# A change to a kernel

A Trainium2 kernel in raw Bass. Each change is traced through the code before it is run; then its result is given, and at the end why.

## The inputs

From the reference program:

~~~python
kernel_name = 'mk_conv_preact_d2_conv_nchw192_r2_4ca40f'
~~~

The reference program's inputs, by name, type and shape:

~~~text
x: float32 [4, 96, 128, 128]
L0_conv_ln_w: float32 [96]
L0_conv_ln_b: float32 [96]
L0_conv_q_w: float32 [96, 96]
L0_conv_q_dw: float32 [96, 1, 3, 3]
L0_conv_kv_w: float32 [48, 96]
L0_conv_kv_dw: float32 [48, 1, 3, 3]
L0_conv_proj_w: float32 [96, 96]
L0_conv_temperature: float32 [8, 1, 1]
L1_conv_w1: float32 [96, 96, 1, 1]
L1_conv_w3: float32 [96, 96, 3, 3]
L1_conv_w5: float32 [96, 96, 5, 5]
L1_conv_wd: float32 [96, 96, 3, 3]
L1_conv_wf: float32 [96, 384, 1, 1]
~~~

## The kernel

This version passes the check below. Parts that the changes do not touch are left out, as marked.

~~~python
from contextlib import ExitStack
import concourse.bass as bass
from concourse import mybir
def build_program(nc, x, ln_w, ln_b, q_w, q_dw, kv_w, kv_dw, proj_w, temperature, w1, w3, w5, wd, wf, out):
    f32, f16, bf16, i32 = mybir.dt.float32, mybir.dt.float16, mybir.dt.bfloat16, mybir.dt.int32
    ALU = mybir.AluOpType
    ACT = mybir.ActivationFunctionType
    AX = mybir.AxisListType
    B, C, H, W = x.shape
    P = 128
    HEADS, GROUPS = 8, 32
    CG = C // GROUPS
    KV = kv_w.shape[0]
    KC = KV // 2
    HD = C // HEADS
    CO = C + KV
    QK = C + KC
    EPS = 1e-5
    BANK = 512
    AR = BANK // W
    AT = H // AR
    AD = 4
    NP = CO + C
    DC = 6
    DK = CO // DC
    DM = 3 * DC
    BW = 129
    GR = 8
    GS = H // GR
    VP = 32
    LR = 8
    LS = H // LR
    XL = LR * W // BANK
    UG = 4
    TAPS = 25
    YSCALE = 32.0
    WTOP = 2048.0
    OR = 3
    BPU = 4
    UR = OR * BPU
    UNITS = -(-H // UR)
    LASTB = -(-(H - (UNITS - 1) * UR) // OR)
    LASTR = H - (UNITS - 1) * UR
    HC = W // 2
    PC = HC + 2
    RW = 2 * PC
    NPT = 5
    PLAIN = NPT * RW
    BLK = PLAIN + NPT * PC
    PART = 2 * (RW + PC)
    PARTS = ((0, 2 * RW, PART), (PART, PART + 3 * RW, BLK))
    plain_at = lambda p: (p - 3) * RW if p > 2 else PART + p * RW
    sum_at = lambda p: 2 * RW + (p - 3) * PC if p > 2 else PART + 3 * RW + p * PC
    YR = UR + 2
    SLOTS = 2 * (BPU + 1)
    KIND_TAPS = (2, 3, 3)
    KIND_AT = (0, 2, 5)
    PLANE_AT = (None, 0, PC)
    POINTS = (4, 3, 1, 0, 2)
    SECOND = {0: 5, 1: 6, 3: 7, 4: 8}
    NRT = 9
    NLOW = NPT + 2 * NRT
    BANKS = ((0, 2, 4, 6, 0), (2, 4, 0, 6, 2))
    KCOL = 256
    unit_blocks = lambda u: LASTB if u == UNITS - 1 else BPU
    ctx = ExitStack()
    with ctx:
        def sb(name, shape, dt=f32):
            return ctx.enter_context(nc.sbuf_tensor(name, shape, dt))
        START = 4
        counted = []
        def sem(name):
            counted.append(ctx.enter_context(nc.semaphore(name)))
            return counted[-1]
        def plain_sem(name):
            return ctx.enter_context(nc.semaphore(name))
        X = sb("X", [C, H * W])
        WORK = CO * H
        region = sb("region", [P, 26478])
        Q = region[:, 0:WORK].rearrange("p (c h) -> p c h", c=CO)
# ... lines 81 to 87 left out
        FOLDED_AT = (2 * 8 * NRT + NLOW) * C // 2 - 5 * 5 * C
        folded = W32[:, FOLDED_AT:].rearrange("p (y n) -> p y n", y=5)
        proj = sb("proj", [C, NP])
        V = sb("V", [P, 3, 3 * CO])
# ... lines 92 to 101 left out
        ps = ctx.enter_context(nc.psum_tensor("ps", [P, 8, BANK], f32))
# ... lines 103 to 111 left out
        T = work[:, 1940:1940 + 2 * DM * BW].rearrange("p (i m x) -> p i m x", i=2, m=DM)
        vT = work[:, 1940:1940 + AT * P]
        S = work[:, 0:2 * GR * QK].rearrange("p (i r c) -> p i r c", i=2, r=GR)
        vs = work[:, 6040:6040 + 2 * GR * VP].rearrange("p (i r c) -> p i r c", i=2, r=GR)
        Qf = region[:, 0:WORK]
        RING = SLOTS * BLK
        ring = lambda k: region[:, k * RING // 2:(k + 1) * RING // 2].bitcast(f16).rearrange("p (s e) -> p s e", e=BLK)
        hi, hi2, lo = (ring(k) for k in range(3))
        LOW_AT = 3 * RING // 2
        CSUM_AT = LOW_AT + BPU * BLK // 2
        PLN_AT = CSUM_AT + BPU * NPT * PC
        Y2_AT = PLN_AT + BPU * PLAIN
        ACC_AT = Y2_AT + YR * RW
        OB_AT = ACC_AT + 3 * UR * HC
# ... lines 126 to 128 left out
        acc = f32at(ACC_AT, 3 * UR * HC).rearrange("p (i c n) -> p i c n", i=OR, c=3)
        LOWF_AT, PLNF_AT, Y2F_AT = LOW_AT, Y2_AT - 5 * PLAIN, ACC_AT
        YF = 5 * OR + 2
        assert LOWF_AT + 5 * BLK // 2 <= PLNF_AT and Y2F_AT + YF * RW <= OB_AT + UR * W
        def buffers(u):
            nb = 5 if u == 0 else unit_blocks(u)
            low_at, pln_at, y2_at, cs_at = (LOWF_AT, PLNF_AT, Y2F_AT, Y2F_AT) if u == 0 else (LOW_AT, PLN_AT, Y2_AT, CSUM_AT)
            low = region[0:C, low_at:low_at + nb * BLK // 2].bitcast(f16).rearrange("p (k e) -> p k e", e=BLK)
            pln = f32at(pln_at, nb * PLAIN).rearrange("p (k e) -> p k e", e=PLAIN)
            y2 = f32at(y2_at, (OR * nb + 2) * RW).rearrange("p (r e) -> p r e", e=RW)
            if u == 0:
                cs = [f32at(at, 5 * n * PC).rearrange("p (k e) -> p k e", k=5) for at, n in ((Y2F_AT + YF * RW, 2), (Y2F_AT, 3))]
            else:
                whole = f32at(cs_at, nb * NPT * PC).rearrange("p (k e) -> p k e", k=nb)
                cs = [whole[:, :, 3 * PC:], whole[:, :, 0:3 * PC], whole]
            return nb, low, pln, y2, cs
        def new_slots(u, i):
            return (0, 5) if u == 0 else (5 * i + 1, 5 * i + 1 + unit_blocks(u))
# ... lines 147 to 165 left out
        def col(i, n=C):
            return small[0:n, i:i + 1]
        LNW, LNB, TEMP, MEAN, VAR, MG, DEV, VG, RSTD, SA, SBI, AMAX, POW, WSC, OSC, DIAG, RN, NMX, DEN, RDEN, RES0 = range(21)
        GMAX, FMAX = 25, 26
        SUM, SQ, SHIFT, SPARE, MEAN2, NSH = 31, 32, 33, 34, 35, 36
        OSC_MHALF, OSC_MSIXTH, OSC_SIXTH, OSC_THIRD, OSC_THIRDS, OSC_HALF = range(37, 43)
        OSCS = ((OSC, 1.0), (OSC_MHALF, -0.5), (OSC_MSIXTH, -1.0 / 6), (OSC_SIXTH, 1.0 / 6), (OSC_THIRD, 1.0 / 3),
                (OSC_THIRDS, 2.0 / 3), (OSC_HALF, 0.5))
        def pair(name):
            return [sem(name + "0"), sem(name + "1")]
# ... lines 176 to 215 left out
        s_zero = sem("zero_rows")
        s_pl = sem("row_planes")
        s_eta = sem("neighbour_differences")
        s_h = sem("high_parts")
        s_l = sem("low_parts")
        s_ext = pair("parts_placed")
        s_extlo = pair("low_parts_placed")
        s_dup = pair("shared_block_copied")
        s_firstp = pair("first_unit_placed")
        s_firstlo = pair("first_unit_low_parts_placed")
        EXT, EXTLO, DUP, FIRSTP, FIRSTLO = 2 * 16, 8 * 16, 6 * 16, 2 * 16, 5 * 16
        NPLACES = 14
        s_cv = sem("convolved_point")
        s_t1 = sem("first_point_copied")
        s_acc = sem("output_steps")
        s_res = sem("residual_added")
        s_out = sem("output_written")
        NPL, NH, NL, NCV, NACC = 8, 8, 4, 5, 9
        s_wt = plain_sem("weights_placed")
        NLOADS = 13
        N_RES, N_AMAX, N_GMAX, N_WSC = 7, 8, 10, 14
        N_COPIES = 4
        N_TURNED = 3 * (3 + 2)
        N_SPLIT = 12 + NRT * 6 + 1
        NPOOL = 17
        N_MEAN, N_VG, N_AFF = 1, 4, 7
        N_PRE, N_PPRE = 7, 2
        N_DIAG, N_SCALED, N_NMX, N_ATT, N_MBLK = 4, 6, 9, 11, 12
        SETS = AT // 4
        N_MEAN2 = N_MBLK + 3
        N_VG2, N_AFF2 = N_MEAN2 + 6, N_MEAN2 + 9
        N_MEANN = N_AFF2 + 3
        N_VGN, N_AFFN = N_MEANN + 6, N_MEANN + 9
        NST, NPST = N_AFFN, 6
        block = ctx.enter_context(nc.Block())
        class Steps:
            def __init__(self, s, base=0):
                self.s, self.base, self.n = s, base, 0
            def done(self, ins):
                ins.then_inc(self.s, 1)
                self.n += 1
            def value(self):
                return self.base + self.n
        @block.sync
        def _(sync):
            loads = [
                (qw, q_w), (kvw, kv_w), (pw, proj_w),
# ... lines 263 to 277 left out
            for dst, src in loads:
                sync.dma_start(dst, src).then_inc(s_w, 16)
            assert len(loads) == NLOADS
            for m in range(LS):
                sync.dma_start(X[:, m * LR * W:(m + 1) * LR * W],
                               x[0:1, :, m * LR:(m + 1) * LR, :].rearrange("o c h w -> (o c) (h w)")).then_inc(s_first[m // UG], 16)
            def stage_rows(b, c, j, free):
                sync.wait_ge(s_ns, b * AT + free + START)
                sync.dma_start(stage[j], x[bass.ds((b + 1) % B, 1), :, c * AR:(c + 1) * AR, :]
                               .rearrange("o c h w -> (o c) (h w)")).then_inc(s_nl[j], 16)
            def place_weights():
                sync.wait_ge(s_split, N_SPLIT)
                places = [(wh[C:P], wh[0:32]), (wl[C:P], wh[32:64])]
                for q in range(2):
                    places.append((wp[32 * q:32 * q + 32, 0:NPT, :], wh[64:C, 0:NPT, q, :]))
                    places.append((wp[64 + 32 * q:96 + 32 * q, 0:2, :], wh[64:C, NPT:NPT + 2, q, :]))
                    places.append((wp[64 + 32 * q:96 + 32 * q, 3:5, :], wh[64:C, NPT + 2:NPT + 4, q, :]))
                for ck in (1, 2):
                    at = NPT + NRT * (ck - 1)
                    for q in range(3):
                        places.append((wp[32 * q:32 * q + 32, at:at + NRT, :], wh[64:C, :, KIND_AT[ck] + q, :]))
                for dst, src in places:
                    sync.dma_start(dst, src).then_inc(s_wt, 16)
                assert len(places) == NPLACES
            def place_groups(signal, dst, low, at, m, k, part):
                x, z, end = PARTS[part]
                last = z - x
                sync.dma_start(dst[64:96, :, x:z - 2], low[64:96, :, x + 2:z]).then_inc(signal, 16)
                sync.dma_start(lo[64:96, at:at + m, z:end], low[64:96, k:k + m, z:end]).then_inc(signal, 16)
                sync.dma_start(lo[96:P, at:at + m, z:end - 1], low[64:96, k:k + m, z + 1:end]).then_inc(signal, 16)
            def place_first(b, part):
                low = buffers(0)[1]
                x, end = PARTS[part][0], PARTS[part][2]
                signal = s_firstp[part]
                sync.wait_ge(s_l, b * UNITS * NL + 2 * part + 2 + START)
                sync.dma_start(hi[C:P, 0:5, x:end], low[0:32, :, x:end]).then_inc(signal, 16)
                sync.dma_start(hi2[C:P, 0:5, x:end], low[32:64, :, x:end]).then_inc(signal, 16)
                sync.dma_start(lo[0:32, 0:5, x:end], low[64:96, :, x:end]).then_inc(s_firstlo[part], 16)
                sync.dma_start(lo[32:64, 0:5, x:end - 1], low[64:96, :, x + 1:end]).then_inc(s_firstlo[part], 16)
                place_groups(s_firstlo[part], lo[:, 0:5], low, 0, BPU, 1, part)
            def place_low(b, u):
                i = u % 2
                nb, low = buffers(u)[0:2]
                a, e = new_slots(u, i)
                flat = lambda t: t.rearrange("p s e -> p (s e)")
                sync.wait_ge(s_l, (b * UNITS + u + 1) * NL + START)
                sync.dma_start(flat(hi[C:P, a:e]), flat(low[0:32])).then_inc(s_ext[i], 16)
                sync.dma_start(flat(hi2[C:P, a:e]), flat(low[32:64])).then_inc(s_ext[i], 16)
                sync.dma_start(flat(lo[0:32, a:e]), flat(low[64:96])).then_inc(s_extlo[i], 16)
                sync.dma_start(flat(lo[32:64, a:e])[:, 0:nb * BLK - 1], flat(low[64:96])[:, 1:nb * BLK]).then_inc(s_extlo[i], 16)
                for part in range(2):
                    place_groups(s_extlo[i], lo[:, a:e], low, 5 * i, nb, 0, part)
            def write_out(b, u):
                r = LASTR if u == UNITS - 1 else UR
                rows = slice(u * UR, u * UR + r)
                sync.wait_ge(s_res, b * UNITS + u + 1 + START)
                sync.dma_start(out[bass.ds(b, 1), :, rows, :].rearrange("o c h w -> (o c) (h w)"), ob[:, 0:r * W]).then_inc(s_out, 16)
                with sync.If(b < B - 1):
                    sync.dma_start(X[:, u * UR * W:(u * UR + r) * W],
                                   x[bass.ds((b + 1) % B, 1), :, rows, :].rearrange("o c h w -> (o c) (h w)")) \
                        .then_inc(s_xlast if u == UNITS - 1 else s_x, 16)
            with sync.Fori(0, B) as b:
                sync.wait_ge(s_q, (b + 1) * AT + START)
                for c in range(AT):
                    stage_rows(b, c, c % 3, c - 2)
                with sync.If(b < 1):
                    place_weights()
                place_first(b, 0)
                place_first(b, 1)
                place_low(b, 1)
                for u in range(UNITS):
                    if u + 2 < UNITS:
                        place_low(b, u + 2)
                    write_out(b, u)
            sync.wait_ge(s_out, B * UNITS * 16 + START)
        @block.gpsimd
        def _(pool):
            n = [0]
            def link(ins):
                n[0] += 1
                ins.then_inc(s_pool0, 1)
                pool.wait_ge(s_pool0, n[0])
# ... lines 360 to 404 left out
                def step(ins):
                    split.done(ins)
                    pool.wait_ge(s_split, split.value())
                pool.wait_ge(s_fold, N_COPIES + 5)
                h = [folded[:, y].rearrange("p (x c) -> p x c", x=5) for y in range(5)]
                def add(a, b_):
                    step(pool.tensor_tensor(wrow, a, b_, ALU.add))
                    return wrow
                def take(a, b_):
                    step(pool.tensor_tensor(wrow, a, b_, ALU.subtract))
                    return wrow
                def columns(rt, row):
                    pairs = row[:, 0:4].rearrange("p (k x) c -> p k x c", x=2)
                    odd, even = pairs[:, :, 1], pairs[:, :, 0]
                    step(pool.tensor_copy(fast[:, 0:2], odd))
                    step(pool.tensor_copy(fast[:, 2:8:5], row[:, 0:5:4]))
                    step(pool.tensor_tensor(fast[:, 3:5], row[:, 2:5:2], odd, ALU.subtract))
                    step(pool.tensor_tensor(fast[:, 5:7], even, odd, ALU.subtract))
                    step(pool.tensor_copy(wh[0:C, rt], fast))
                    step(pool.tensor_tensor(wl[0:C, rt], fast, wh[0:C, rt], ALU.subtract))
# ... lines 425 to 450 left out
                def residual(u, r):
                    pool.wait_ge(s_acc, (b * UNITS + u + 1) * NACC + START)
                    pool.tensor_tensor(ob[:, 0:r * W], ob[:, 0:r * W], X[:, bass.ds(u * UR * W, r * W)], ALU.add).then_inc(s_res, 1)
                def differences(u, whole):
                    n = b * UNITS + u
                    nb, _, pln, y2, _ = buffers(whole)
                    rows = y2.rearrange("p r e -> p (r e)")
                    at = lambda r: rows[:, r * RW:r * RW + nb * OR * RW].rearrange("p (k e) -> p k e", k=nb)[:, :, 0:2 * RW]
                    pool.wait_ge(s_h, n * NH + START)
                    pool.wait_ge(s_l, n * NL + START)
                    pool.wait_ge(s_y2, n + 1 + START)
                    pool.tensor_tensor(pln[:, :, 3 * RW:PLAIN], at(2), at(1), ALU.subtract).then_inc(s_eta, 1)
# ... lines 463 to 474 left out
        def _(pe):
# ... lines 476 to 510 left out
            pe.wait_ge(s_fold, N_COPIES + 5)
            def keep_warm(bank, count):
                for _ in range(count):
                    mm(ps[:, bank, 0:P], ident[:], ident[:], start=True, stop=True)
            def group_mean(st, moment, ready, at):
                pe.wait_ge(s_st, ready + START)
                st.done(mm(ps[0:C, 7, at:at + 1], gmean[:], col(moment), start=True, stop=True))
            NEXT_AT = 500
# ... lines 519 to 525 left out
            with pe.Fori(0, B) as b:
                st = Steps(s_pst, N_PPRE + b * NPST)
                sv = N_PRE + b * NST
                pe.wait_ge(s_acc, b * UNITS * NACC + START)
                keep_warm(0, 2)
                with pe.Fori(0, AT // AD) as t4:
                    for i in range(AD):
# ... lines 533 to 535 left out
                        for r in range(AR):
                            last = mm(ps[:, 2 * i + r // 2, r % 2 * 256:r % 2 * 256 + NP], y1[:, i, r * W:(r + 1) * W],
                                      proj[:], start=True, stop=True)
                        last.then_inc(s_pa, 1)
                pe.wait_ge(s_pq, b * AT + AT - AD + 1 + START)
                keep_warm(0, 27)
# ... lines 542 to 581 left out
                for k in range(SETS):
                    for j in range(AR):
                        if k >= 2:
                            pe.wait_ge(s_x1, (b * SETS + k - 2) * AR + j + 1 + START)
                        mm(ps[0:C, 4 * (k % 2) + j, :], mblk[VP * j:VP * (j + 1), :],
                           vT[VP * j:VP * (j + 1), k * BANK:(k + 1) * BANK], start=True, stop=True).then_inc(s_o, 1)
                pe.wait_ge(s_x1, (b * SETS + SETS - 1) * AR + START)
                keep_warm(0, 22)
                group_mean(st, MEAN2, sv + N_MEAN2, 0)
                keep_warm(0, 4)
                group_mean(st, VG, sv + N_VG2, 0)
                keep_warm(0, 64)
                def unit(u, i, k2, first, blocks, between):
                    n = b * UNITS + u
                    at = 5 * i
                    for g, p in enumerate(POINTS):
                        bank = BANKS[i][g]
                        if g == 0:
                            if first:
                                pe.wait_ge(s_wt, NPLACES * 16)
                                pe.wait_ge(s_h, n * NH + 4 + START)
                                pe.wait_ge(s_firstp[0], (b + 1) * FIRSTP + START)
                            else:
                                pe.wait_ge(s_dup[1 - i], (b * 5 + k2 + i) * DUP + START)
                                pe.wait_ge(s_h, (n + 1) * NH + START)
                                pe.wait_ge(s_ext[i], (b * 5 + k2 + i) * EXT + START)
                            pe.wait_ge(s_acc, (n - 1) * NACC + 5 + START)
                        elif g == 1 + i:
                            pe.wait_ge(s_acc, (n - 1) * NACC + 7 + START)
                        elif g == 4:
                            pe.wait_ge(s_t1, n + 1 + START)
                        if first and g == 2:
                            pe.wait_ge(s_h, n * NH + 8 + START)
                            pe.wait_ge(s_firstp[1], (b + 1) * FIRSTP + START)
                        split, late = first and g in (0, 2), []
                        for c, ck in enumerate((1, 2, 0)):
                            o = ps[0:C, bank:bank + 2, :].rearrange("p b n -> p (b n)")[:, ck * KCOL:ck * KCOL + blocks * HC]
                            def window(t, rows, second, x):
                                a = (sum_at(p) if ck == 0 else plain_at(p) + PLANE_AT[ck]) + x
                                return t[0:rows, at + second:at + second + blocks, a:a + HC]
# ... lines 622 to 632 left out
                                for rt, second in rts:
                                    steps.append((wp[0:96, NPT + NRT * (ck - 1) + rt, :], window(lo, 96, second, 0)))
                            if split and ck == 0:
                                pe.wait_ge(s_firstlo[g // 2], (b + 1) * FIRSTLO + START)
                                for at_, w, src in late:
                                    mm(at_, w, src, start=False, stop=True, skip_group_check=True)
                            for k, (w, src) in enumerate(steps):
                                if split and ck > 0 and k >= n_high:
                                    late.append((o, w, src))
                                    continue
                                if g == 0 and c == 0 and k == n_high and not first:
                                    pe.wait_ge(s_extlo[i], (b * 5 + k2 + i) * EXTLO + START)
                                last = mm(o, w, src, start=k == 0, stop=k == len(steps) - 1, skip_group_check=split and ck > 0)
                        last.then_inc(s_cv, 1)
                        if g in between:
                            between[g]()
                def next_mean():
                    pe.wait_ge(s_acc, (b * UNITS + UNITS - 2) * NACC + 7 + START)
                    group_mean(st, MEAN, sv + N_MEANN, NEXT_AT)
                unit(0, 0, 0, True, BPU, {})
# ... lines 653 to 657 left out
                unit(UNITS - 1, 0, k2 + 1, False, LASTB,
                     {0: next_mean, 1: lambda: group_mean(st, VG, sv + N_VGN, NEXT_AT),
                      2: lambda: pe.wait_ge(s_sqrt, b * 3 + 4 + START)})
                assert st.n == NPST
        @block.scalar
        def _(act):
# ... lines 664 to 674 left out
            NEXT_AT = 500
            def deviation(products, at):
                act.wait_ge(s_pst, products + START)
                act.activation(col(RSTD), ps[0:C, 7, at:at + 1], ACT.Sqrt, bias=epsc[0:C]).then_inc(s_sqrt, 1)
            deviation(N_PPRE, 0)
            with act.Fori(0, B) as b:
# ... lines 681 to 683 left out
                def normed(t, i):
                    act.wait_ge(s_pa, b * AT + t + 1 - AD + START)
                    act.activation(y1[:, i, :], X[:, bass.ds(t * BANK, BANK)], ACT.Identity,
                                   bias=col(SBI), scale=col(SA)).then_inc(s_y1, 1)
                def squares(t, i):
                    act.wait_ge(s_pa, b * AT + t + 1 + START)
                    act.wait_ge(s_vr, b * AT + t - 1 + START)
                    act.activation(sq[:, i % 2], ps[:, 2 * i:2 * i + 2, :].rearrange("p b (r c) -> p (b r) c", r=2)[:, :, CO:NP],
                                   ACT.Square, scale=float(C) ** -0.5).then_inc(s_sq, 1)
                def deviations(t, i):
                    act.wait_ge(s_vr, b * AT + t + 1 + START)
                    act.activation(sd[:, i, :], vr[:, i, :], ACT.Sqrt, bias=epsc[:]).then_inc(s_sd, 1)
# ... lines 696 to 698 left out
                def quad(t4):
                    for i in range(AD):
                        squares(t4 * AD + i, i)
                        normed(t4 * AD + AD + i, i)
                        deviations(t4 * AD + i, i)
# ... lines 704 to 710 left out
                def evict(k2, i):
                    act.wait_ge(s_dw, b * DK + k2 * 2 + i + 1 + START)
                    act.activation(Q[:, bass.ds((k2 * 2 + i) * DC, DC), :].rearrange("p (k c) h -> p k (c h)", k=2),
                                   ps[:, 4 + 2 * i:6 + 2 * i, 0:3 * H], ACT.Copy).then_inc(s_qd, 1)
                def next_sums(c, j, loads, first=False):
                    act.wait_ge(s_nl[j], loads * 16 + START)
                    total = act.activation(ps[0:C, j, :], stage[j], ACT.Copy, accum_out=nsums[:, bass.ds(c, 1)])
                    if first:
                        total.then_inc(s_nsh, 1)
                        act.wait_ge(s_nsh, b * 2 + 1 + START)
                        act.activation(col(NSH), nsums[:, 0:1], ACT.Copy, scale=-1.0 / BANK).then_inc(s_nsh, 1)
                        act.wait_ge(s_nsh, b * 2 + 2 + START)
                    act.wait_ge(s_ns, b * AT + c + START)
                    act.activation(ps[0:C, 3, :], stage[j], ACT.Square, bias=col(NSH),
                                   accum_out=nsums[:, bass.ds(AT + c, 1)]).then_inc(s_ns, 1)
                def pair_of(k2, count, first=False):
                    evict(k2, 0)
                    for j in range(count):
                        if j == 1:
                            evict(k2, 1)
                        next_sums(k2 * 3 + j, j, b * (11 if j < 2 else 10) + k2 + 1, first and j == 0)
                    if count < 2:
                        evict(k2, 1)
# ... lines 734 to 763 left out
                FIRST_ACT = 9
                def rows_normed(u, whole):
                    y2 = buffers(whole)[3]
                    first, r = (0, FIRST_ACT) if whole == 0 else (u * UR + 1, YR if whole < UNITS - 1 else LASTR - 1)
                    src = X[:, 0:r * W] if whole == 0 else X[:, bass.ds(first * W, r * W)]
                    y2 = y2[:, 2:2 + r] if whole == 0 else y2[:, 0:r]
                    act.activation(y2.rearrange("p r (c j) -> p r c j", c=2)[:, :, :, 1:1 + HC],
                                   src.rearrange("p (r j c) -> p r c j", j=HC, c=2),
                                   ACT.Identity, bias=col(SBI), scale=col(SA)).then_inc(s_y2, 1)
                def highs(u, i, whole, midway=None):
                    n = b * UNITS + u
                    nb, _, pln, _, cs = buffers(whole)
                    a, e = new_slots(whole, i)
                    def copied(part):
                        x, z, end = PARTS[part]
                        act.wait_ge(s_h, n * NH + 4 * part + 2 + START)
                        act.activation(hi2[0:C, a:e, x:z], hi[0:C, a:e, x:z], ACT.Copy).then_inc(s_h, 1)
                        act.activation(hi2[0:C, a:e, z:end], hi[0:C, a:e, z:end], ACT.Copy).then_inc(s_h, 1)
                    def plain(dst, part):
                        x, z, end = PARTS[part]
                        src = pln[:, :, 3 * RW:PLAIN] if part == 0 else pln[:, :, 0:3 * RW]
                        act.activation(dst[0:C, a:e, x:z], src, ACT.Copy).then_inc(s_h, 1)
                    def sums(dst, part):
                        x, z, end = PARTS[part]
                        src = cs[part]
                        act.activation(dst[0:C, a:e, z:end], src, ACT.Copy).then_inc(s_h, 1)
                    if whole == 0:
                        for part in range(2):
                            act.wait_ge(s_pl, n * NPL + (3, 7)[part] + START)
                            plain(hi, part)
                            act.wait_ge(s_pl, n * NPL + (4, 8)[part] + START)
                            sums(hi, part)
                            if part:
                                midway()
                            copied(part)
                    else:
                        act.wait_ge(s_pl, n * NPL + 6 + START)
                        plain(hi, 1)
                        plain(hi, 0)
                        act.wait_ge(s_pl, n * NPL + 8 + START)
                        for dst in (hi, hi2):
                            if dst is hi2:
                                if midway:
                                    midway()
                                plain(hi2, 1)
                                plain(hi2, 0)
                            sums(dst, 0)
                            sums(dst, 1)
                def copy_shared(u, i, k2, first):
                    n = b * UNITS + u
                    at, to = 5 * i + BPU, 5 * (1 - i)
                    if first:
                        act.wait_ge(s_h, (n + 1) * NH + START)
                        for part in range(2):
                            act.wait_ge(s_firstp[part], (b + 1) * FIRSTP + START)
                            act.wait_ge(s_firstlo[part], (b + 1) * FIRSTLO + START)
                    else:
                        act.wait_ge(s_ext[i], (b * 5 + k2 + i) * EXT + START)
                        act.wait_ge(s_extlo[i], (b * 5 + k2 + i) * EXTLO + START)
                    act.wait_ge(s_cv, n * NCV + START)
                    for t, rows, x, end in ((hi, slice(0, P), 0, BLK), (hi2, slice(0, P), 0, BLK),
                                            (lo, slice(0, 64), 0, PART - 1), (lo, slice(0, 64), PART, BLK - 1),
                                            (lo, slice(64, 96), 0, 2 * RW - 2), (lo, slice(64, 96), PART, PART + 3 * RW - 2)):
                        act.dma_start(t[rows, to, x:end], t[rows, at, x:end]).then_inc(s_dup[i], 16)
                def first_point(u, i, blocks):
                    n = b * UNITS + u
                    bank = BANKS[i][0]
                    act.wait_ge(s_cv, n * NCV + 1 + START)
                    act.wait_ge(s_acc, n * NACC + START)
                    act.activation(acc[:, 1, :, 0:blocks * HC],
                                   ps[0:C, bank:bank + 2, :].rearrange("p b n -> p (b n)")[:, 0:3 * KCOL]
                                   .rearrange("p (c n) -> p c n", c=3)[:, :, 0:blocks * HC],
                                   ACT.Copy, scale=col(OSC_MHALF)).then_inc(s_t1, 1)
                def window(m, i, k2, whole):
                    n = b * UNITS + m
                    if whole > 1:
                        act.wait_ge(s_pl, n * NPL + 6 + START)
                    if whole > 1:
                        rows_normed(m + 1, whole)
                    act.wait_ge(s_cv, n * NCV + START)
                    if whole > 1:
                        act.wait_ge(s_dup[1 - i], (b * 5 + k2 + i) * DUP + START)
                    if whole == 1:
                        highs(m + 1, 1 - i, whole, lambda: first_point(m, i, BPU))
                    else:
                        highs(m + 1, 1 - i, whole)
                    copy_shared(m, i, k2, whole == 1)
                    if whole > 1:
                        first_point(m, i, BPU)
                act.wait_ge(s_st, sv + N_AFF2 + START)
                rows_normed(0, 0)
                highs(0, 0, 0, lambda: rows_normed(1, 1))
                window(0, 0, 0, 1)
                with act.Fori(0, (UNITS - 3) // 2) as k2:
                    window(k2 * 2 + 1, 1, k2, 2)
                    window(k2 * 2 + 2, 0, k2 + 1, 2)
# ... lines 860 to 863 left out
        def _(dve):
            v = nc.vector
            setup = Steps(s_dv)
            def link(steps, ins):
                steps.done(ins)
                dve.wait_ge(steps.s, steps.value())
# ... lines 870 to 879 left out
            def statistics(m):
                for k in range(XL):
                    v.bn_stats(stats[:, bass.ds(m * XL + k, 1), :].rearrange("p o s -> p (o s)"),
                               X[:, bass.ds((m * XL + k) * BANK, BANK)]).then_inc(s_bn, 1)
            def first_statistics(k):
                dve.wait_ge(s_first[k], UG * 16)
                with dve.Fori(k * UG, (k + 1) * UG) as m:
                    statistics(m)
# ... lines 888 to 909 left out
            NEXT_AT = 500
            def spread_of(st, pst, mean, spread, at):
                dve.wait_ge(s_pst, pst + 1 + START)
                link(st, v.tensor_copy(col(MG), ps[0:C, 7, at:at + 1]))
                link(st, v.tensor_tensor(col(DEV), col(mean), col(MG), ALU.subtract))
                link(st, v.scalar_tensor_tensor(col(VG), col(DEV), col(DEV), col(VAR), ALU.mult, spread))
            def affine(st, root, scale):
                dve.wait_ge(s_sqrt, root + START)
                link(st, v.reciprocal(col(RSTD), col(RSTD)))
                link(st, v.tensor_scalar(col(SA), col(RSTD), scale, None, ALU.mult))
                st.done(v.scalar_tensor_tensor(col(SBI), col(MG), -1.0, col(SA), ALU.mult, ALU.mult))
            def moments(st, source, mean, shift):
                link(st, v.tensor_reduce(col(SUM), source[:, 0:AT], AX.X, ALU.add))
                link(st, v.tensor_scalar(col(SHIFT), col(SUM), -1.0 / (H * W) if shift == MEAN else 1.0 / (H * W), col(shift),
                                         ALU.mult, ALU.add))
                link(st, v.tensor_scalar(col(mean), col(SUM), 1.0 / (H * W), None, ALU.mult))
            def squares_of(st, source):
                link(st, v.tensor_reduce(col(SQ), source[:, AT:], AX.X, ALU.add))
                link(st, v.tensor_scalar(col(VAR), col(SQ), 1.0 / (H * W), None, ALU.mult))
                link(st, v.scalar_tensor_tensor(col(VAR), col(SHIFT), col(SHIFT), col(VAR), ALU.mult, ALU.subtract))
# ... lines 930 to 936 left out
            with dve.Fori(0, B) as b:
# ... lines 938 to 940 left out
                def variances(t, i):
                    dve.wait_ge(s_sq, b * AT + t + 1 + START)
                    v.tensor_reduce(vr[:, i, :], sq[:, i % 2], AX.X, ALU.add).then_inc(s_vr, 1)
                def scaled(t, i):
                    n = b * AT + t
                    dve.wait_ge(s_sd, n + 1 + START)
                    v.reciprocal(rr[:, i, :], sd[:, i, :]).then_inc(s_rr, 1)
                    dve.wait_ge(s_rr, n + 1 + START)
                    dve.wait_ge(s_q, n - 1 + START)
                    v.tensor_tensor(pq[:, i % 2], ps[:, 2 * i:2 * i + 2, :].rearrange("p b (r c) -> p (b r) c", r=2)[:, :, 0:CO],
                                    rr[:, i, :].unsqueeze(2).broadcast_to([P, AR, CO]), ALU.mult).then_inc(s_pq, 1)
# ... lines 952 to 1024 left out
                def planes(u, whole):
# ... lines 1026 to 1029 left out
                    at = lambda r, count: rows[:, r * RW:r * RW + nb * OR * RW].rearrange("p (k e) -> p k e", k=nb)[:, :, 0:count * RW]
                    done = lambda k: dve.wait_ge(s_pl, n * NPL + k + START)
                    dve.wait_ge(s_l, n * NL + START)
                    dve.wait_ge(s_y2, n + 1 + START)
                    if whole == 0:
                        dve.wait_ge(s_y2v, b + 1 + START)
                    if whole == 1:
                        dve.wait_ge(s_h, (n - 1) * NH + 6 + START)
                    if whole > 1:
                        dve.wait_ge(s_eta, b * (UNITS - 2) + u - 1 + START)
                    flat = pln.rearrange("p k e -> p (k e)").rearrange("p (q e) -> p q e", e=RW)
                    def wide(steps=1):
                        v.tensor_tensor(pln[:, :, 0:3 * RW], at(2, 3), at(0, 3), ALU.subtract).then_inc(s_pl, steps)
                    def narrow():
                        v.tensor_tensor(pln[:, :, 3 * RW:PLAIN], at(2, 2), at(1, 2), ALU.subtract).then_inc(s_pl, 1)
                    def point_0_and_inf():
                        v.scalar_tensor_tensor(slot(0), slot(0), -2.0, slot(1), ALU.mult, ALU.add).then_inc(s_pl, 1)
                        v.scalar_tensor_tensor(slot(2), slot(1), -2.0, slot(2), ALU.mult, ALU.add).then_inc(s_pl, 1)
                    def points_1():
                        v.scalar_tensor_tensor(slot(3), slot(3), -2.0, slot(4), ALU.mult, ALU.add).then_inc(s_pl, 1)
                        v.scalar_tensor_tensor(slot(4), at(1, 1), -2.0, slot(4), ALU.mult, ALU.add).then_inc(s_pl, 1)
                    def column_sums(part):
                        p0, p1 = ((3, 5), (0, 3))[part]
                        pairs = pln[:, :, p0 * RW:p1 * RW].rearrange("p k (q e) -> p k q e", e=RW)
                        v.tensor_tensor(cs[part].rearrange("p k (q j) -> p k q j", j=PC),
                                        pairs[:, :, :, PC:RW], pairs[:, :, :, 1:1 + PC], ALU.add).then_inc(s_pl, 1)
# ... lines 1056 to 1069 left out
                    else:
                        if whole == 1:
                            narrow()
                        wide(1 if whole == 1 else 2)
                        if whole == 1:
                            done(1)
                        points_1()
                        done(2)
                        point_0_and_inf()
                        done(6)
                        if whole == 1:
                            for part in range(2):
                                dve.wait_ge(s_firstp[part], (b + 1) * FIRSTP + START)
                                dve.wait_ge(s_firstlo[part], (b + 1) * FIRSTLO + START)
                        v.tensor_tensor(cs[2].rearrange("p k (q j) -> p (k q) j", j=PC), flat[:, :, PC:RW], flat[:, :, 1:1 + PC],
                                        ALU.add).then_inc(s_pl, 2)
                def lows(u, i, k2, whole, part=None):
# ... lines 1087 to 1089 left out
                    if whole > 1:
                        dve.wait_ge(s_ext[1 - i], (b * 5 + k2) * EXT + START)
                        dve.wait_ge(s_extlo[1 - i], (b * 5 + k2) * EXTLO + START)
                    def low_of(x, end, src):
                        v.tensor_tensor(low[:, :, x:end], src, hi[0:C, a:e, x:end], ALU.subtract).then_inc(s_l, 1)
                    def plain(part, high):
                        x, z, end = PARTS[part]
                        dve.wait_ge(s_h, n * NH + high + START)
                        low_of(x, z, pln[:, :, 3 * RW:PLAIN] if part == 0 else pln[:, :, 0:3 * RW])
                    def sums(part, high):
                        x, z, end = PARTS[part]
                        dve.wait_ge(s_h, n * NH + high + START)
                        low_of(z, end, cs[part])
                    if whole == 0:
                        plain(part, 4 * part + 1)
                        dve.wait_ge(s_pl, n * NPL + 4 * part + 4 + START)
                        sums(part, 4 * part + 2)
                    else:
                        plain(1, 1)
                        plain(0, 2)
                        dve.wait_ge(s_pl, (n + 1) * NPL + START)
                        sums(0, 3)
                        sums(1, 4)
                def product(i, g, blocks):
                    bank = BANKS[i][g]
                    return ps[0:C, bank:bank + 2, :].rearrange("p b n -> p (b n)")[:, 0:3 * KCOL] \
                        .rearrange("p (c n) -> p c n", c=3)[:, :, 0:blocks * HC]
                def first_rows(u, i, blocks):
                    n = b * UNITS + u
                    row = lambda r: acc[:, r, :, 0:blocks * HC]
                    step = lambda dst, g, factor, src: v.scalar_tensor_tensor(
                        row(dst), product(i, g, blocks), col(factor), row(src), ALU.mult, ALU.add).then_inc(s_acc, 1)
                    dve.wait_ge(s_t1, n + 1 + START)
                    dve.wait_ge(s_cv, n * NCV + 2 + START)
                    step(2, 1, OSC_MSIXTH, 1)
                    step(1, 1, OSC_SIXTH, 1)
                    dve.wait_ge(s_cv, n * NCV + 3 + START)
                    dve.wait_ge(s_acc, n * NACC + 1 + START)
                    step(0, 2, OSC_SIXTH, 2)
                    dve.wait_ge(s_acc, n * NACC + 2 + START)
                    step(1, 2, OSC_THIRD, 1)
                    step(2, 2, OSC_THIRDS, 2)
                def last_rows(u, i, blocks):
                    n = b * UNITS + u
                    row = lambda r: acc[:, r, :, 0:blocks * HC]
                    step = lambda dst, g, factor: v.scalar_tensor_tensor(
                        row(dst), product(i, g, blocks), col(factor), row(dst), ALU.mult, ALU.add).then_inc(s_acc, 1)
                    dve.wait_ge(s_cv, n * NCV + 4 + START)
                    dve.wait_ge(s_acc, n * NACC + 5 + START)
                    step(0, 3, OSC_HALF)
                    dve.wait_ge(s_cv, n * NCV + 5 + START)
                    step(2, 4, OSC)
                def outputs(u, blocks):
                    n = b * UNITS + u
                    grid = ob.rearrange("p (k i j c) -> p c i k j", i=OR, j=HC, c=2)[:, :, :, 0:blocks]
                    kind = lambda c: acc[:, :, c, 0:blocks * HC].rearrange("p i (k j) -> p i k j", j=HC)
                    dve.wait_ge(s_acc, n * NACC + 7 + START)
                    dve.wait_ge(s_out, n * 16 + START)
                    for c in range(2):
                        v.tensor_tensor(grid[:, c], kind(1 + c), kind(0), ALU.add).then_inc(s_acc, 1)
                def window(m, i, k2, whole):
                    planes(m + 1, whole)
                    last_rows(m - 1, 1 - i, BPU)
                    lows(m + 1, 1 - i, k2 + i, whole)
                    outputs(m - 1, BPU)
                    first_rows(m, i, BPU)
                FIRST_ACT = 9
# ... lines 1157 to 1180 left out
_INS = ['x', 'L0_conv_ln_w', 'L0_conv_ln_b', 'L0_conv_q_w', 'L0_conv_q_dw', 'L0_conv_kv_w', 'L0_conv_kv_dw',
        'L0_conv_proj_w', 'L0_conv_temperature', 'L1_conv_w1', 'L1_conv_w3', 'L1_conv_w5', 'L1_conv_wd', 'L1_conv_wf']
def kernel(**inputs):
# ... lines 1184 to 1189 left out
    for name in _INS:
        a = _np.ascontiguousarray(inputs[name])
        arrays[f"in_{name}_dram"] = a
        args.append(nc.dram_tensor(f"in_{name}_dram", a.shape, _mybir.dt.from_np(a.dtype), kind="ExternalInput").ap())
    shape = inputs['x'].shape
    args.append(nc.dram_tensor("out_0_dram", shape, _mybir.dt.float32, kind="ExternalOutput").ap())
# ... lines 1196 to 1199 left out
~~~

## The check

Each version is built for the chip and then run in the instruction-level simulator with its race detector on. The run must end, and the outputs must be finite and agree with the reference within bounds. A version can fail by a data race, a semaphore race, a deadlock, NaN or inf, wrong values, a read of memory that it has not written, or a refusal by the build. The simulator fills memory that was never written with NaN and refuses most reads of bytes that still belong to an earlier tile.

## Change 1, to the kernel above

~~~diff
--- before.py
+++ after.py
@@ -60,14 +60,14 @@
     SECOND = {0: 5, 1: 6, 3: 7, 4: 8}
     NRT = 9
     NLOW = NPT + 2 * NRT
-    BANKS = ((0, 2, 4, 6, 0), (2, 4, 0, 6, 2))
+    BANKS = ((0, 4, 2, 6, 0), (2, 4, 0, 6, 2))
     KCOL = 256
     unit_blocks = lambda u: LASTB if u == UNITS - 1 else BPU
     ctx = ExitStack()
     with ctx:
         def sb(name, shape, dt=f32):
             return ctx.enter_context(nc.sbuf_tensor(name, shape, dt))
-        START = 4
+        START = 8
         counted = []
         def sem(name):
             counted.append(ctx.enter_context(nc.semaphore(name)))
@@ -230,7 +230,7 @@
         s_acc = sem("output_steps")
         s_res = sem("residual_added")
         s_out = sem("output_written")
-        NPL, NH, NL, NCV, NACC = 8, 8, 4, 5, 9
+        NPL, NH, NL, NCV, NACC = 8, 8, 4, 5, 11
         s_wt = plain_sem("weights_placed")
         NLOADS = 13
         N_RES, N_AMAX, N_GMAX, N_WSC = 7, 8, 10, 14
@@ -256,6 +256,24 @@
                 self.n += 1
             def value(self):
                 return self.base + self.n
+        def place_groups(queue, signal, dst, low, at, m, k, part):
+            x, z, end = PARTS[part]
+            last = z - x
+            queue.dma_start(dst[64:96, :, x:z - 2], low[64:96, :, x + 2:z]).then_inc(signal, 16)
+            queue.dma_start(lo[64:96, at:at + m, z:end], low[64:96, k:k + m, z:end]).then_inc(signal, 16)
+            queue.dma_start(lo[96:P, at:at + m, z:end - 1], low[64:96, k:k + m, z + 1:end]).then_inc(signal, 16)
+        def place_first(queue, b, part, tiles=True, groups=True):
+            low = buffers(0)[1]
+            x, end = PARTS[part][0], PARTS[part][2]
+            signal = s_firstp[part]
+            queue.wait_ge(s_l, b * UNITS * NL + 2 * part + 2 + START)
+            if tiles:
+                queue.dma_start(hi[C:P, 0:5, x:end], low[0:32, :, x:end]).then_inc(signal, 16)
+                queue.dma_start(hi2[C:P, 0:5, x:end], low[32:64, :, x:end]).then_inc(signal, 16)
+                queue.dma_start(lo[0:32, 0:5, x:end], low[64:96, :, x:end]).then_inc(s_firstlo[part], 16)
+                queue.dma_start(lo[32:64, 0:5, x:end - 1], low[64:96, :, x + 1:end]).then_inc(s_firstlo[part], 16)
+            if groups:
+                place_groups(queue, s_firstlo[part], lo[:, 0:5], low, 0, BPU, 1, part)
         @block.sync
         def _(sync):
             loads = [
@@ -299,22 +317,6 @@
                 for dst, src in places:
                     sync.dma_start(dst, src).then_inc(s_wt, 16)
                 assert len(places) == NPLACES
-            def place_groups(signal, dst, low, at, m, k, part):
-                x, z, end = PARTS[part]
-                last = z - x
-                sync.dma_start(dst[64:96, :, x:z - 2], low[64:96, :, x + 2:z]).then_inc(signal, 16)
-                sync.dma_start(lo[64:96, at:at + m, z:end], low[64:96, k:k + m, z:end]).then_inc(signal, 16)
-                sync.dma_start(lo[96:P, at:at + m, z:end - 1], low[64:96, k:k + m, z + 1:end]).then_inc(signal, 16)
-            def place_first(b, part):
-                low = buffers(0)[1]
-                x, end = PARTS[part][0], PARTS[part][2]
-                signal = s_firstp[part]
-                sync.wait_ge(s_l, b * UNITS * NL + 2 * part + 2 + START)
-                sync.dma_start(hi[C:P, 0:5, x:end], low[0:32, :, x:end]).then_inc(signal, 16)
-                sync.dma_start(hi2[C:P, 0:5, x:end], low[32:64, :, x:end]).then_inc(signal, 16)
-                sync.dma_start(lo[0:32, 0:5, x:end], low[64:96, :, x:end]).then_inc(s_firstlo[part], 16)
-                sync.dma_start(lo[32:64, 0:5, x:end - 1], low[64:96, :, x + 1:end]).then_inc(s_firstlo[part], 16)
-                place_groups(s_firstlo[part], lo[:, 0:5], low, 0, BPU, 1, part)
             def place_low(b, u):
                 i = u % 2
                 nb, low = buffers(u)[0:2]
@@ -326,7 +328,7 @@
                 sync.dma_start(flat(lo[0:32, a:e]), flat(low[64:96])).then_inc(s_extlo[i], 16)
                 sync.dma_start(flat(lo[32:64, a:e])[:, 0:nb * BLK - 1], flat(low[64:96])[:, 1:nb * BLK]).then_inc(s_extlo[i], 16)
                 for part in range(2):
-                    place_groups(s_extlo[i], lo[:, a:e], low, 5 * i, nb, 0, part)
+                    place_groups(sync, s_extlo[i], lo[:, a:e], low, 5 * i, nb, 0, part)
             def write_out(b, u):
                 r = LASTR if u == UNITS - 1 else UR
                 rows = slice(u * UR, u * UR + r)
@@ -342,8 +344,8 @@
                     stage_rows(b, c, c % 3, c - 2)
                 with sync.If(b < 1):
                     place_weights()
-                place_first(b, 0)
-                place_first(b, 1)
+                place_first(sync, b, 0)
+                place_first(sync, b, 1, groups=False)
                 place_low(b, 1)
                 for u in range(UNITS):
                     if u + 2 < UNITS:
@@ -526,7 +528,7 @@
             with pe.Fori(0, B) as b:
                 st = Steps(s_pst, N_PPRE + b * NPST)
                 sv = N_PRE + b * NST
-                pe.wait_ge(s_acc, b * UNITS * NACC + START)
+                pe.wait_ge(s_acc, (b * UNITS - 1) * NACC + 7 + START)
                 keep_warm(0, 2)
                 with pe.Fori(0, AT // AD) as t4:
                     for i in range(AD):
@@ -586,7 +588,7 @@
                         mm(ps[0:C, 4 * (k % 2) + j, :], mblk[VP * j:VP * (j + 1), :],
                            vT[VP * j:VP * (j + 1), k * BANK:(k + 1) * BANK], start=True, stop=True).then_inc(s_o, 1)
                 pe.wait_ge(s_x1, (b * SETS + SETS - 1) * AR + START)
-                keep_warm(0, 22)
+                keep_warm(0, 8)
                 group_mean(st, MEAN2, sv + N_MEAN2, 0)
                 keep_warm(0, 4)
                 group_mean(st, VG, sv + N_VG2, 0)
@@ -606,14 +608,14 @@
                                 pe.wait_ge(s_h, (n + 1) * NH + START)
                                 pe.wait_ge(s_ext[i], (b * 5 + k2 + i) * EXT + START)
                             pe.wait_ge(s_acc, (n - 1) * NACC + 5 + START)
-                        elif g == 1 + i:
+                        elif g == 2:
                             pe.wait_ge(s_acc, (n - 1) * NACC + 7 + START)
                         elif g == 4:
                             pe.wait_ge(s_t1, n + 1 + START)
                         if first and g == 2:
                             pe.wait_ge(s_h, n * NH + 8 + START)
                             pe.wait_ge(s_firstp[1], (b + 1) * FIRSTP + START)
-                        split, late = first and g in (0, 2), []
+                        split, late = g == 0 or first and g == 2, []
                         for c, ck in enumerate((1, 2, 0)):
                             o = ps[0:C, bank:bank + 2, :].rearrange("p b n -> p (b n)")[:, ck * KCOL:ck * KCOL + blocks * HC]
                             def window(t, rows, second, x):
@@ -633,15 +635,16 @@
                                 for rt, second in rts:
                                     steps.append((wp[0:96, NPT + NRT * (ck - 1) + rt, :], window(lo, 96, second, 0)))
                             if split and ck == 0:
-                                pe.wait_ge(s_firstlo[g // 2], (b + 1) * FIRSTLO + START)
+                                if first:
+                                    pe.wait_ge(s_firstlo[g // 2], (b + 1) * FIRSTLO + START)
+                                else:
+                                    pe.wait_ge(s_extlo[i], (b * 5 + k2 + i) * EXTLO + START)
                                 for at_, w, src in late:
                                     mm(at_, w, src, start=False, stop=True, skip_group_check=True)
                             for k, (w, src) in enumerate(steps):
                                 if split and ck > 0 and k >= n_high:
                                     late.append((o, w, src))
                                     continue
-                                if g == 0 and c == 0 and k == n_high and not first:
-                                    pe.wait_ge(s_extlo[i], (b * 5 + k2 + i) * EXTLO + START)
                                 last = mm(o, w, src, start=k == 0, stop=k == len(steps) - 1, skip_group_check=split and ck > 0)
                         last.then_inc(s_cv, 1)
                         if g in between:
@@ -829,7 +832,7 @@
                     n = b * UNITS + u
                     bank = BANKS[i][0]
                     act.wait_ge(s_cv, n * NCV + 1 + START)
-                    act.wait_ge(s_acc, n * NACC + START)
+                    act.wait_ge(s_acc, (n - 1) * NACC + 9 + START)
                     act.activation(acc[:, 1, :, 0:blocks * HC],
                                    ps[0:C, bank:bank + 2, :].rearrange("p b n -> p (b n)")[:, 0:3 * KCOL]
                                    .rearrange("p (c n) -> p c n", c=3)[:, :, 0:blocks * HC],
@@ -853,6 +856,7 @@
                 act.wait_ge(s_st, sv + N_AFF2 + START)
                 rows_normed(0, 0)
                 highs(0, 0, 0, lambda: rows_normed(1, 1))
+                place_first(act, b, 1, tiles=False)
                 window(0, 0, 0, 1)
                 with act.Fori(0, (UNITS - 3) // 2) as k2:
                     window(k2 * 2 + 1, 1, k2, 2)
@@ -1035,8 +1039,6 @@
                         dve.wait_ge(s_y2v, b + 1 + START)
                     if whole == 1:
                         dve.wait_ge(s_h, (n - 1) * NH + 6 + START)
-                    if whole > 1:
-                        dve.wait_ge(s_eta, b * (UNITS - 2) + u - 1 + START)
                     flat = pln.rearrange("p k e -> p (k e)").rearrange("p (q e) -> p q e", e=RW)
                     def wide(steps=1):
                         v.tensor_tensor(pln[:, :, 0:3 * RW], at(2, 3), at(0, 3), ALU.subtract).then_inc(s_pl, steps)
@@ -1073,9 +1075,15 @@
                         wide(1 if whole == 1 else 2)
                         if whole == 1:
                             done(1)
-                        points_1()
-                        done(2)
-                        point_0_and_inf()
+                        if whole > 1:
+                            done(2)
+                            point_0_and_inf()
+                            dve.wait_ge(s_eta, b * (UNITS - 2) + u - 1 + START)
+                            points_1()
+                        else:
+                            points_1()
+                            done(2)
+                            point_0_and_inf()
                         done(6)
                         if whole == 1:
                             for part in range(2):
@@ -1121,6 +1129,7 @@
                         row(dst), product(i, g, blocks), col(factor), row(src), ALU.mult, ALU.add).then_inc(s_acc, 1)
                     dve.wait_ge(s_t1, n + 1 + START)
                     dve.wait_ge(s_cv, n * NCV + 2 + START)
+                    dve.wait_ge(s_acc, n * NACC + START)
                     step(2, 1, OSC_MSIXTH, 1)
                     step(1, 1, OSC_SIXTH, 1)
                     dve.wait_ge(s_cv, n * NCV + 3 + START)
@@ -1142,11 +1151,12 @@
                 def outputs(u, blocks):
                     n = b * UNITS + u
                     grid = ob.rearrange("p (k i j c) -> p c i k j", i=OR, j=HC, c=2)[:, :, :, 0:blocks]
-                    kind = lambda c: acc[:, :, c, 0:blocks * HC].rearrange("p i (k j) -> p i k j", j=HC)
+                    kind = lambda rows, c: acc[:, rows, c, 0:blocks * HC].rearrange("p i (k j) -> p i k j", j=HC)
                     dve.wait_ge(s_acc, n * NACC + 7 + START)
                     dve.wait_ge(s_out, n * 16 + START)
-                    for c in range(2):
-                        v.tensor_tensor(grid[:, c], kind(1 + c), kind(0), ALU.add).then_inc(s_acc, 1)
+                    for rows in (slice(1, 2), slice(0, 3, 2)):
+                        for c in range(2):
+                            v.tensor_tensor(grid[:, c, rows], kind(rows, 1 + c), kind(rows, 0), ALU.add).then_inc(s_acc, 1)
                 def window(m, i, k2, whole):
                     planes(m + 1, whole)
                     last_rows(m - 1, 1 - i, BPU)
~~~

### Trace

1. The diff, in order.
- BANKS row 0 becomes (0,4,2,6,0).
- START goes 4→8 and NACC 9→11.
- `place_groups` and `place_first` move to block scope with a `queue` argument. Part 1 is split: tiles on sync, groups on act (`s_firstp[1]`, `s_firstlo[1]`, `lo`, `low`).
- PE's loop-head wait on `s_acc` drops to +7 of the previous unit; `keep_warm` 22→8.
- PE's +7 wait sits at g==2 for both parities, and every g==0 point is split with deferred `late` matmuls and a later `s_extlo` wait.
- `first_point` waits for +9 of the previous unit.
- `planes` for whole>1 waits for `s_eta` later and swaps its two steps.
- `first_rows` gains an `s_acc` wait; `outputs` runs as four instructions.

2. Sizes. The ring views give C=96, and BW=129 with AR=4 fits W=H=128. Then HC=64, PC=66, RW=132, PLAIN=660, BLK=990, UNITS=11, LASTB=3. ACC_AT=22638, OB_AT=24942, and the end is 26478, which equals the declared region. No buffer grows.

3. START. For n=0 the most negative `s_acc` target is -11+5+8=2; the others are -11+7+8=4 and -11+9+8=6. All are at most 8, the intended base of a counted semaphore. The code that sets the base is left out; it presumably uses START. No printed wait goes negative.

4. Increments of `s_acc` per unit: `first_rows` 5, `last_rows` 2, `outputs` 2×2=4, total 11. The residual waits for `(b*UNITS+u+1)*NACC`, so it sees all four output pieces. The counts agree.

5. PSUM reuse. A product covers two banks. Even unit after odd unit (2,4,0,6,2):
- g0 in 0-1, last read by g2 steps 3–5: +5 covers it.
- g1 in 4-5, last read by steps 1–2: also +5.
- g2 in 2-3, last read by g4's step 7: the new +7 wait covers it.
- g3 in 6-7, read by step 6: covered.
- g4 in 0-1, its own g0, released by `s_t1`.

Odd unit after even (0,4,2,6,0): g0 in 2-3 was g2 (+5), g1 in 4-5 was g1 (+5), g2 in 0-1 was g4 (+7), g3 as before, g4 by `s_t1`. Reader and writer never share a bank here. In the last unit `next_mean` writes bank 7 column 500 after its +7 wait, and `s_sqrt` is awaited before g3. Closed.

6. Do the deferred matmuls lose partial sums? ck=1 is columns 256–511 of the first bank, ck=2 is 0–255 of the second, ck=0 is 0–255 of the first. Order: ck=1 high with start, ck=2 high with start in another bank, then the late lows with start=False, then ck=0 with start. The ck=0 start clears the first bank's written bits, as the Trainium skill's PSUM page states for `first_mm`, but ck=1 is already complete. The late ones therefore add. `late` holds evaluated `o`, `w` and `src`, so loop rebinding is harmless. `window(lo, ...)` operands are deferred behind `s_extlo`, which precedes both late and ck=0. The lines computing `n_high` are left out; the old wait placed lo readers from `n_high` on. For LASTB=3, late and high cover the same 192 columns.

7. PE's loop head, b=1: the target is 10*11+7 after START. At 7 every DVE read of products is finished, and ACT's copy of bank 0 preceded `s_t1`. So warm-up and projection writes meet no PSUM reader. The four `outputs` may still be reading acc and writing ob. Could ACT's `sq` writes, released by `s_pa`, hit acc? The declarations of y1, sq and sd are left out, so this stays unresolved. DVE's own writes follow its outputs. Q spans 0..18432 if CO=144, below acc.

8. `first_point` at +9. `outputs` first does `slice(1, 2)` for c=0,1, giving 8 and 9, so row 1's readers have completed. The remaining two read `slice(0, 3, 2)`, rows 0 and 2, while ACT writes row 1: disjoint bytes. `first_rows` step(2,1) then overwrites row 2, and the added `s_acc >= n*NACC+START` waits for those reads. step(1,1) reads row 1 after `s_t1`. Shapes on both sides are [96, 1 or 2, blocks, 64], and the strided slice form already occurs elsewhere.

9. `planes`, whole>1. `wide(2)` → done(2) → slots 0 and 2 → `s_eta` → slots 3 and 4 → done(6). That is 2+2+2=6. Slot 3 and the old slot 4 come from gpsimd, awaited before use. Slot 0 reads slot 1, and slot 2 reads slot 1, which neither writes.

10. The removed early `s_eta` wait also carried gpsimd's `s_h >= n*NH`. Can `wide` for unit 2 overwrite pln while ACT's hi2 copies of unit 1 (h=5,6) still read it? `s_l` alone only implies h≥4. However `s_y2 >= n+1` is incremented by `rows_normed(2)` inside window(1), and ACT issues it after all of `highs(1)` in window(0). The skill's tensor-engine page calls ScalarE's queue strict FIFO, and the counts in this kernel rely on ordered completion. The same holds for unit 10 in window(9). For unit 1, where `rows_normed(1, 1)` comes midway in `highs(0)`, the explicit +6 wait remains. The cs readers are covered alike.

11. Part 1 DMAs. Sync issues two on `s_firstp[1]` (32) and two on `s_firstlo[1]` (32); act issues three more (48), so 80=FIRSTLO. Every waiter needs the full sum, so mixed completion order cannot satisfy it early. Act waits for `s_l`+4, produced by DVE from h=5 and 6, which ACT issued before `copied(1)`; no cycle. `low` is not overwritten before DVE's `s_firstlo` waits, and `lo` is read by PE and `copy_shared` behind the same waits. For b=1, `s_l` comes after the attention phase as before. Names `lo`, `PARTS` and `buffers` are in scope.

12. `keep_warm` 8 writes only bank 0 scratch, with no reader.

13. Weighing: no fault is established. The riskiest new access is `wide` writing pln, closed by `dve.wait_ge(s_y2, n + 1 + START)` with ACT's order. The residual doubt is the unseen placement of `sq` against acc at the relaxed loop head, which would be a race. The forecast is a pass.

Verdict before the run: it passes the check (chance of passing: 82 in 100).

### Result

The version failed with a data race.

~~~text
RaceCondition: Single-core race (core 0)
READ(region) without proper synchronization with prior op WRITE(region) which is Pool instruction #153, but this READ is only synchronized with Pool instructions through #151.
Prior Instruction I-1097 :  PL Memset out=[dt.float32@region_set+21714:[[26478, 96], [1, 528]]] mode=Const constant=0  update:S[zero_rows]++1
Current Instruction I-5013 : DVE TensorTensor out=[dt.float32@region_set+18150:[[26478, 96], [660, 3], [1, 396]]] in=[dt.float32@region_set+21054:[[26478, 96], [1, 1188]], dt.float32@region_set+20790:[[26478, 96], [1, 1188]]] op=AluOpType.subtract  update:S[row_planes]+=2
~~~

## Trying a fix

The current instruction is DVE's `wide` for the last unit: output at PLN_AT=18150, three blocks of 660, inputs at Y2_AT+264=21054 and Y2_AT=20790. The earlier one is Pool's Memset #153 at 21714, which is y2 row 7, four rows long. X supplies only LASTR-1=7 rows there, so rows 7 to 10 are zeroed by Pool. Both inputs read nine rows, and both reach row 7. The waits on `s_l` and `s_y2` bring DVE only to Pool #151. Before the change, the wait on `s_eta`, raised by Pool's `differences` after that Memset (likely, as its line is left out), came ahead of `wide`; the change moved it behind. Step 9 checked only pln's slots. The last unit needs that wait before `wide`. The `s_zero` counts are not printed, while the `s_eta` target is known; other units can keep the late wait.

~~~diff
--- before.py
+++ after.py
@@ -1073,4 +1073,6 @@
                         if whole == 1:
                             narrow()
+                        if whole == UNITS - 1:
+                            dve.wait_ge(s_eta, b * (UNITS - 2) + u - 1 + START)
                         wide(1 if whole == 1 else 2)
                         if whole == 1:
~~~

For the last unit DVE again waits for Pool's subtraction before reading the zeroed rows, as in the passing version. Pool's `differences` does not need this unit's `wide`, so no cycle arises, and no count changes. The earlier units passed the detector with the late wait. What remains is a fault later in the run: the relaxed PE wait at the next image against unseen buffers, or a left-out wait on `s_pl` that relied on the old step order. Chance of passing: 80 in 100.

The patched version passed the check.

The pass confirms that the early `s_eta` wait orders `wide` after the zeroing. That rested on a guess, marked likely, that `differences` follows the Memset in left-out lines. The patch cures the fault but adds more order than needed: in the last unit `wide` also waits for Pool's subtraction, giving up the change's overlap there. The later `s_eta` wait is redundant for that unit. The patched version was not run on a chip.

## Why change 1 failed

The rule that decides the case is in the Trainium skill's architecture overview: engines are ordered only by semaphores, and unsynchronised access to the same memory is a real hazard. Before the change, the `s_eta` wait ahead of `wide` protected the padding rows as well as the result of `differences`. On a chip a late memset would give stale edge rows. How often it would be late was not run.

The trace in hindsight. Step 10 went wrong. It asked what else "the removed early `s_eta` wait also carried", but followed only `s_h` and the reuse of `pln` and the `cs` buffers. It never asked who writes every row of `y2` that `wide` reads.

The printed code raised the question. `YR if whole < UNITS - 1 else LASTR - 1` stops short of the rows that `wide` spans. `s_zero = sem("zero_rows")` names another writer's signal. `differences` reads rows 7 to 9 too, with no wait on `s_zero` among its printed waits.

Step 13 repeated the miss: it called the write of `pln` by `wide` the riskiest new access, closed by the `s_y2` wait, left only the doubt about `sq`, and did not mention the reads of `y2` by `wide`. Step 9's step sum is right. Step 7's doubt about `sq` against `acc` did not show up in the patched version, which keeps the same loop head. That settles nothing about the chip.

To carry over. When a wait on another engine is moved below an instruction, list every range that instruction reads or writes, in each form of the unit and the partial last one too, and name the earlier accesses that each must follow and the wait that still orders them. The moved wait may have ordered padding writes as well as the result it is named for.
